# A change to a kernel

A Trainium2 kernel in raw Bass. Each change is traced through the code before it is run; then its result is given, and at the end why.

## The inputs

From the reference program:

~~~python
kernel_name = 'mk_conv_attn_hybrid_d4_conv_nhwc256_r4_a59cac'
~~~

The reference program's inputs, by name, type and shape:

~~~text
x: float32 [2, 16, 16, 64]
L0_conv_qkv_w: float32 [64, 192]
L0_conv_qkv_b: float32 [192]
L0_conv_rpb: float32 [8, 13, 13]
L0_conv_proj_w: float32 [64, 64]
L0_conv_proj_b: float32 [64]
L0_conv_g1_w: float32 [64, 16]
L0_conv_g1_b: float32 [16]
L0_conv_g2_w: float32 [16, 1]
L0_conv_g2_b: float32 [1]
L0_conv_ln_g: float32 [64]
L0_conv_ln_b: float32 [64]
L1_conv_gamma: float32 [64]
L1_conv_beta: float32 [64]
L1_conv_Wq: float32 [64, 64]
L1_conv_bq: float32 [64]
L1_conv_Wk: float32 [64, 64]
L1_conv_bk: float32 [64]
L1_conv_Wv: float32 [64, 64]
L1_conv_bv: float32 [64]
L1_conv_Wp: float32 [64, 64]
L1_conv_bp: float32 [64]
L2_attn_Wqkv: float32 [3, 64, 192]
L2_attn_Wproj: float32 [64, 64]
L2_attn_bproj: float32 [64]
L2_ffn_gate_w: float32 [64, 8]
L2_ffn_gate_b: float32 [8]
L2_ffn_W1: float32 [8, 64, 128]
L2_ffn_b1: float32 [8, 128]
L2_ffn_W2: float32 [8, 128, 64]
L2_ffn_b2: float32 [8, 64]
L3_attn_fc_w: float32 [64, 64]
L3_attn_fc_b: float32 [64]
L3_attn_score_w: float32 [64]
L3_ffn_U_i: float32 [64, 64]
L3_ffn_V_i: float32 [64, 64]
L3_ffn_b_i: float32 [64]
L3_ffn_U_f: float32 [64, 64]
L3_ffn_V_f: float32 [64, 64]
L3_ffn_b_f: float32 [64]
L3_ffn_U_c: float32 [64, 64]
L3_ffn_V_c: float32 [64, 64]
L3_ffn_b_c: float32 [64]
L3_ffn_U_o: float32 [64, 64]
L3_ffn_V_o: float32 [64, 64]
L3_ffn_b_o: float32 [64]
~~~

## The kernel

This version passes the check below. Parts that the changes do not touch are left out, as marked.

~~~python
from contextlib import ExitStack
import concourse.bass as bass
from concourse import mybir
F32 = mybir.dt.float32
BF16 = mybir.dt.bfloat16
F16 = mybir.dt.float16
U32 = mybir.dt.uint32
ALU = mybir.AluOpType
ACT = mybir.ActivationFunctionType
AX = mybir.AxisListType
P = 128
B, SIDE, C = 2, 16, 64
N = SIDE * SIDE
HALVES = N // P
HEADS, HD, K = 8, 8, 7
BAND = 11
KEYS = BAND * SIDE
KCH = KEYS // 2
KROW0 = (0, SIDE - BAND)
APAD, BPAD = 4, 9
AROWS, BCOLS = 2 * K - 1 + 2 * APAD, 2 * K - 1 + 2 * BPAD
E, HID = 8, 128
DIL = (1, 2, 3)
UP_FIRST = 5
PADT = 3
CHUNK = 8
STEPS_IN_BODY = 2 * CHUNK
HSCALE = 256.0
GATES = "gio"
CONST = dict(ident=P, centre=P, means=B, heads=HEADS)
BANDS = dict(band=HALVES * KEYS)
LATER = dict(group=P, eighths=B, dup0=P, diff=P, iota=E, onehot=E * P)
W0 = dict(q=P, k=P, v=P, g1=32, g2=P, proj0=C, proj1=C)
W1 = dict(q=P, k=P, v=P, p=P)
W2 = {f"{n}{d}": P for d in range(3) for n in "qkv"} | dict(proj=P)
W3 = dict(gate=E, b2=C, up=E * HID, down=E * C)
W4 = dict(fc=P, s0=P, s1=P)
W5 = {f"U{g}": P for g in GATES} | {f"V{g}": P for g in GATES} | {f"b{g}": P for g in GATES}
VEC = ["bq0", "bk0", "bv0_0", "bv0_1", "bp0", "g1b", "g2b", "lng", "lnb", "gamma", "beta", "bq1", "bk1", "bv1", "bp1",
       "bp2", "fcb"] + [f"b1_{e}" for e in range(E)]
VECS = {n: 1 for n in VEC} | dict(gateb=E)
def width(columns):
    return sum(columns.values())
def cols(tile, columns, name):
    at = 0
    for n, w in columns.items():
        if n == name:
            return tile[:, at:at + w]
        at += w
    raise KeyError(name)
def build(nc, x, const, bands, later, vec, positions, w0, w1, w2, w3, w4, w5, out):
    with ExitStack() as ctx:
        def sb(name, shape, dt=F32):
            return ctx.enter_context(nc.sbuf_tensor(name, shape, dt))
        semaphores = {}
        def on(name):
            if name not in semaphores:
                semaphores[name] = ctx.enter_context(nc.semaphore("s_" + name))
            return semaphores[name]
        bank = [ctx.enter_context(nc.psum_tensor(f"bank{i}", [P, 512], F32)) for i in range(8)]
        xtm = sb("xtm", [P, HALVES, B, C])
        cst, bnd, ltr = sb("cst", [P, width(CONST)]), sb("bnd", [P, width(BANDS)]), sb("ltr", [P, width(LATER)])
        vcs = sb("vcs", [P, width(VECS)])
        w0s, w1s, w2s = sb("w0s", [P, width(W0)]), sb("w1s", [P, width(W1)]), sb("w2s", [P, width(W2)])
        w3s, w4s, w5s = sb("w3s", [P, width(W3)]), sb("w4s", [P, width(W4)]), sb("w5s", [P, width(W5)])
        bias = sb("bias", [P, HALVES, HEADS, KEYS])
        def c(name):
            for tile, columns in ((cst, CONST), (bnd, BANDS), (ltr, LATER)):
                if name in columns:
                    return cols(tile, columns, name)
        def v(name):
            return cols(vcs, VECS, name)
        xf = sb("xf", [P, N])
        q0 = sb("q0", [P, B, N])
# ... lines 75 to 106 left out
        t1 = sb("t1", [P, N])
        x2 = sb("x2", [P, N])
        kp, vp = sb("kp", [P, 3, N + 2 * PADT]), sb("vp", [P, 3, N + 2 * PADT])
        qk = sb("qk", [P, 3, 3, N])
        le, le2, lw = (sb(n, [P, 3, 3, HALVES * B]) for n in ("le", "le2", "lw"))
        lmx, lsum, lrec = (sb(n, [P, 3, HALVES * B]) for n in ("lmx", "lsum", "lrec"))
        wb = sb("wb", [P, 3, 3, HALVES, P])
# ... lines 114 to 150 left out
        up_bank, weight_bank = (bank[0], bank[1], bank[5]), (bank[2], bank[3], bank[6])
        v2_bank = (bank[6], bank[7], bank[0])
        UNITS = [(b, qt, pair) for qt in range(HALVES) for b in range(B) for pair in range(HEADS // 2)]
        NU = len(UNITS)
# ... lines 155 to 157 left out
        def _(sp):
# ... lines 159 to 162 left out
            sp.dma_start(bias[:, 1], positions[:, 1]).then_inc(on("bias_in1"), 16)
            for w, name, dram in ((ltr, "later_in", later), (w1s, "w1_in", w1), (w2s, "w2_in", w2), (w3s, "w3_in", w3),
                                  (w5s, "w5_in", w5), (w4s, "w4_in", w4)):
                sp.dma_start(w[:], dram).then_inc(on(name), 16)
# ... lines 167 to 199 left out
            pool.tensor_copy(flat[:, 0], vsc[:]).then_inc(on("v_split"), 1)
            pool.wait_ge(on("v_split"), 2)
            pool.tensor_tensor(vr1[:], vsc[:], flat[:, 0], ALU.subtract).then_inc(on("v_split"), 1)
            pool.wait_ge(on("v_split"), 3)
            pool.tensor_copy(flat[:, 1], vr1[:]).then_inc(on("v_split"), 1)
            pool.wait_ge(on("v_split"), 4)
            pool.tensor_tensor(vr2[:], vr1[:], flat[:, 1], ALU.subtract).then_inc(on("v_split"), 1)
            pool.wait_ge(on("v_split"), 5)
            pool.tensor_copy(flat[:, 2], vr2[:]).then_inc(on("v_parts"), 1)
        @block.scalar
        def _(act):
            asked = [0]
            def ask_table(function):
                asked[0] += 1
                act.activation(junk[:, asked[0]:asked[0] + 1], epsc[:, 0:1], function).then_inc(on("table"), 1)
            act.dma_start(w0s[:], w0).then_inc(on("w0_in"), 16)
            act.dma_start(vcs[:], vec).then_inc(on("vec_in"), 16)
            act.dma_start(bias[:, 0], positions[:, 0]).then_inc(on("bias_in0"), 16)
            act.wait_ge(on("g1_mm"), 1)
            act.wait_ge(on("vec_in"), 16)
            act.activation(g1[:], bank[3][0:32, 0:N], ACT.Relu, bias=v("g1b")[0:32]).then_inc(on("g1_ready"), 1)
            act.wait_ge(on("vch_zero"), 1)
            act.wait_ge(on("v0_mm"), 4)
            act.activation(vch[:, :, :, 0:HD].rearrange("p a h d -> p (a h) d"),
                           bank[2][0:KCH, :].rearrange("p (a d) -> p a d", d=HD), ACT.Copy).then_inc(on("vch"), 1)
            act.wait_ge(on("g2_mm"), 1)
            act.wait_ge(on("g2bh"), 1)
            act.activation(gateh[:], bank[7][:, 0:N], ACT.Tanh, bias=g2bh[:], scale=0.5).then_inc(on("gateh"), 1)
            def numerators(u):
                act.wait_ge(on("neg_max"), 2 * u + 2)
                if u >= 5:
                    act.wait_ge(on("p_turned"), u - 4)
                for h in range(2):
                    k = 2 * u + h
                    act.activation(pr[:, u % 5, h], sc[:, u % 4, h], ACT.Exp, bias=nmx[:, k:k + 1], scale=-1.0,
                                   accum_out=sums[:, k:k + 1]).then_inc(on("p_ready"), 1)
            def turned_copy(u):
                act.wait_ge(on("p_turned"), u + 1)
                if u >= 3:
                    act.wait_ge(on("pv_mm"), u - 2)
                act.activation(pt[:, u % 3].rearrange("p a c -> p (a c)"), bank[4 + u % 2][0:KCH, :], ACT.Copy)\
                   .then_inc(on("pt_ready"), 1)
            for u in range(NU + 3):
                if u < NU:
                    numerators(u)
                if u >= 3:
                    turned_copy(u - 3)
            act.wait_ge(on("pv_mm"), NU)
            act.activation(of[:, 1], bank[7][:], ACT.Identity, bias=v("bv0_1")).then_inc(on("of1"), 1)
            def root(n):
                ask_table(ACT.Sqrt)
                act.wait_ge(on("dif_mm"), n)
                act.activation(sq[:], dif_bank[n][:, 0:N], ACT.Square).then_inc(on("squares"), 1)
                act.wait_ge(on("var_mm"), n)
                act.wait_ge(on("eps_set"), 2)
                act.activation(sd[:].rearrange("p h b -> p (h b)"), var_bank[n][:, 0:HALVES * B], ACT.Sqrt,
                               bias=epsc[:, 0:1]).then_inc(on("root"), 1)
            root(1)
            act.wait_ge(on("gvar"), 1)
            act.activation(gtm[:, 2:3], gtm[:, 1:2], ACT.Sqrt, scale=-1.0, bias=epsc[:, 1:2]).then_inc(on("gsd"), 1)
            act.wait_ge(on("k1_mm"), 1)
            act.activation(k1[:], bank[1][:, 0:N], ACT.Identity, bias=v("bk1")).then_inc(on("k1"), 1)
            act.wait_ge(on("v1_mm"), 1)
            act.activation(v1[:].rearrange("p a c -> p (a c)"), bank[6][:, 0:N], ACT.Copy).then_inc(on("v1"), 1)
            for u in range(4):
                act.wait_ge(on("neg_max1"), u + 1)
                act.activation(p1[:, u], bank[2 + u][:, 0:N], ACT.Exp, bias=nm1[:, u:u + 1], scale=-1.0,
                               accum_out=sm1[:, u:u + 1]).then_inc(on("p1_ready"), 1)
            act.wait_ge(on("p1_turned"), 4)
            act.activation(pt1[:, 1].rearrange("p a c -> p (a c)"), bank[0][:], ACT.Copy).then_inc(on("pt1_1"), 1)
            root(2)
            act.wait_ge(on("kpad_zero"), 1)
            act.wait_ge(on("vpad_zero"), 1)
            for d in range(3):
                act.wait_ge(on("qkv2_mm"), 2 * d + 1)
                act.activation(kp[:, d, PADT:PADT + N], bank[d][:, 0:N], ACT.Copy).then_inc(on("k2_ready"), 1)
            for d in range(3):
                act.wait_ge(on("qkv2_mm"), 7 + d)
                act.activation(vp[:, d, PADT:PADT + N], v2_bank[d][:, 0:N], ACT.Copy).then_inc(on("v2_ready"), 1)
            ask_table(ACT.Exp)
            act.wait_ge(on("shifted"), 1)
            act.activation(le2[:], le[:], ACT.Exp).then_inc(on("e2_ready"), 1)
            root(3)
            act.wait_ge(on("lg2"), 1)
            act.activation(eg[:], lg2[:], ACT.Exp).then_inc(on("eg"), 1)
            for e in range(E):
                act.wait_ge(on("up_mm"), e + 1)
                act.activation(hg[:, e], up_bank[e % 3][:], ACT.Gelu, bias=v(f"b1_{e}")).then_inc(on("gelu"), 1)
            act.wait_ge(on("cw_turned"), 1)
            act.activation(cwf[:], bank[4][0:E, 0:B * N], ACT.Copy).then_inc(on("cwf"), 1)
            root(4)
            ask_table(ACT.Sigmoid)
            act.wait_ge(on("fc_mm"), 1)
            act.activation(qt4[:], bank[2][:, 0:N], ACT.Tanh, bias=v("fcb")).then_inc(on("qt4"), 1)
            act.wait_ge(on("score_mm"), 1)
            act.activation(wsig[:], bank[3][:, 0:N], ACT.Sigmoid).then_inc(on("wsig"), 1)
            root(5)
            ask_table(ACT.Sigmoid)
            with act.Fori(0, N, STEPS_IN_BODY) as base:
                for u in range(STEPS_IN_BODY):
                    t, pre, at = base + u, (u // CHUNK) * 3, u % CHUNK
                    act.wait_ge(on("i_pre"), t + 1)
                    act.activation(gi[:], bank[pre + 1][:, at:at + 1], ACT.Sigmoid)
                    act.wait_ge(on("g_pre"), t + 1)
                    act.activation(gt, bank[pre][:, at:at + 1], ACT.Tanh).then_inc(on("gates"), 1)
                    act.wait_ge(on("o_pre"), t + 1)
                    act.wait_ge(on("hc_ready"), t + 1)
                    act.activation(go[:, u % 2:u % 2 + 1], bank[pre + 2][:, at:at + 1], ACT.Sigmoid)\
                       .then_inc(on("o_gate"), 1)
                    act.wait_ge(on("gates"), t + 1)
                    act.activation(tc, gt, ACT.Tanh, scale=gi[:], bias=hc[:]).then_inc(on("tanh_c"), 1)
        @block.tensor
        def _(pe):
            mm = pe.matmul
            def keep_clock(free_bank, n):
                for _ in range(n):
                    mm(free_bank[:], blank[:, 0:P], blank[:], start=True, stop=True, skip_group_check=True)
            pe.wait_ge(on("x_in"), 16 * HALVES)
            pe.wait_ge(on("const_in"), 16)
            for h in range(HALVES):
                pe.transpose(bank[7][:, h * P:(h + 1) * P], xtm[:, h].rearrange("p b c -> p (b c)"), ident)\
                  .then_inc(on("x_turned"), 1)
            pe.wait_ge(on("w0_in"), 16)
            pe.wait_ge(on("xf"), 1)
            mm(bank[0][:, 0:N], cols(w0s, W0, "q"), xf[:], start=True, stop=True).then_inc(on("q0_mm"), 1)
            mm(bank[1][:, 0:N], cols(w0s, W0, "k"), xf[:], start=True, stop=True).then_inc(on("k0_mm"), 1)
            mm(bank[3][0:32, 0:N], cols(w0s, W0, "g1"), xf[:], start=True, stop=True).then_inc(on("g1_mm"), 1)
            for qt in range(HALVES):
                for ch in range(2):
                    at = KROW0[qt] * SIDE + ch * KCH
                    mm(bank[2][0:KCH, (2 * qt + ch) * P:(2 * qt + ch + 1) * P], xf[:, at:at + KCH],
                       cols(w0s, W0, "v"), start=True, stop=True).then_inc(on("v0_mm"), 1)
            def scores(u):
                b, qt, pair = UNITS[u]
                at = KROW0[qt] * SIDE
                if u >= 4:
                    pe.wait_ge(on("neg_max"), 2 * (u - 3))
                else:
                    pe.wait_ge(on("km"), 2 * pair + 2)
                if u == 2:
                    pe.wait_ge(on("vch"), 1)
                mm(bank[u % 4][:, 0:2 * KEYS], q0[:, b, qt * P:(qt + 1) * P],
                   km[:, 2 * pair:2 * pair + 2, at:at + KEYS], start=True, stop=True).then_inc(on("s_mm"), 1)
            def turn(u):
                pe.wait_ge(on("normalised"), u + 1)
                if u >= 2:
                    pe.wait_ge(on("pt_ready"), u - 1)
                for h in range(2):
                    for ch in range(2):
                        m = pe.transpose(bank[4 + u % 2][0:KCH, (2 * h + ch) * P:(2 * h + ch + 1) * P],
                                         pr[:, u % 5, h, ch * KCH:(ch + 1) * KCH], ident)
                m.then_inc(on("p_turned"), 1)
            def values(u):
                b, qt, pair = UNITS[u]
                pe.wait_ge(on("pt_ready"), u + 1)
                for h in range(2):
                    g, j = divmod(2 * pair + h, 4)
                    for ch in range(2):
                        m = mm(bank[6 + g][32 * j:32 * (j + 1), (b * HALVES + qt) * P:(b * HALVES + qt + 1) * P],
                               vch[:, 2 * qt + ch, b * HEADS + 2 * pair + h], pt[:, u % 3, 2 * h + ch],
                               start=(ch == 0), stop=(ch == 1))
                m.then_inc(on("pv_mm"), 1)
            pe.wait_ge(on("q0"), B)
            for u in range(NU + 5):
                if u < NU:
                    scores(u)
                if u == 1:
                    pe.wait_ge(on("g1_ready"), 1)
                    mm(bank[7][:, 0:N], cols(w0s, W0, "g2")[0:32], g1[:], start=True, stop=True).then_inc(on("g2_mm"), 1)
                if 3 <= u < NU + 3:
                    turn(u - 3)
# ... lines 371 to 374 left out
            pe.wait_ge(on("blank_set"), 1)
            keep_clock(bank[4], 3)
            for g in range(2):
                pe.wait_ge(on(f"of{g}"), 1)
                for b in range(B):
                    m = mm(bank[1][b * C:(b + 1) * C, 0:N], cols(w0s, W0, f"proj{g}"), of[:, g, b * N:(b + 1) * N],
                           start=(g == 0), stop=(g == 1), skip_group_check=True)
            m.then_inc(on("proj0_mm"), 1)
            keep_clock(bank[4], 3)
            def b_part(parity, k):
                return mm(bank[3 * parity + k][:, 0:CHUNK], w5s[:, (6 + k) * P:(7 + k) * P], ones[:],
                          start=True, stop=False, skip_group_check=True)
            def norm(n, src):
                mm(dif_bank[n][:, 0:N], c("centre"), src, start=True, stop=True).then_inc(on("dif_mm"), 1)
                keep_clock(rs_bank[n], 2)
                if n < 5:
                    keep_clock(rs_bank[n], 1)
                else:
                    b_part(0, 0)
                pe.wait_ge(on("squares"), n)
                for h in range(HALVES):
                    m = mm(var_bank[n][:, h * B:(h + 1) * B], sq[:, h * P:(h + 1) * P], c("means"), start=True, stop=True)
                m.then_inc(on("var_mm"), 1)
                if n == 5:
                    b_part(0, 1)
                    b_part(0, 2)
                keep_clock(rs_bank[n], 3)
                pe.wait_ge(on("rs"), n)
                for h in range(HALVES):
                    m = pe.transpose(rs_bank[n][:, h * P:(h + 1) * P], rsw[:, h].rearrange("p b c -> p (b c)"), ident)
                m.then_inc(on("rs_mm"), 1)
                keep_clock(var_bank[n], 2)
            pe.wait_ge(on("y0"), 1)
            norm(1, y0[:])
            keep_clock(bank[1], 4)
            pe.wait_ge(on("later_in"), 16)
            pe.wait_ge(on("gst"), 1)
            mm(bank[2][:, 0:2], c("group"), gst[:], start=True, stop=True).then_inc(on("group_mm"), 1)
            keep_clock(bank[1], 7)
            pe.wait_ge(on("w1_in"), 16)
            pe.wait_ge(on("xn"), 1)
            mm(bank[0][:, 0:N], cols(w1s, W1, "q"), xn[:], start=True, stop=True).then_inc(on("q1_mm"), 1)
            mm(bank[1][:, 0:N], cols(w1s, W1, "k"), xn[:], start=True, stop=True).then_inc(on("k1_mm"), 1)
            for h in range(HALVES):
                m = mm(bank[6][:, h * P:(h + 1) * P], xn[:, h * P:(h + 1) * P], cols(w1s, W1, "v"),
                       start=True, stop=True)
            m.then_inc(on("v1_mm"), 1)
            pe.wait_ge(on("q1"), 1)
            pe.wait_ge(on("k1"), 1)
            for u in range(4):
                b, qt = u // 2, u % 2
                r = slice(b * C, (b + 1) * C)
                mm(bank[2 + u][:, 0:N], q1[r, qt * P:(qt + 1) * P], k1[r, :], start=True, stop=True)\
                    .then_inc(on("s1_mm"), 1)
            keep_clock(bank[1], 5)
            for u in range(4):
                b, qt = u // 2, u % 2
                pe.wait_ge(on("pn1"), u + 1)
                for ch in range(HALVES):
                    m = pe.transpose((bank[7] if b == 0 else bank[0])[:, ch * N + qt * P:ch * N + (qt + 1) * P],
                                     pn1[:, u, ch * P:(ch + 1) * P], ident)
                m.then_inc(on("p1_turned"), 1)
            pe.wait_ge(on("v1"), 1)
            keep_clock(bank[6], 3)
            for b in range(B):
                pe.wait_ge(on(f"pt1_{b}"), 1)
                for ch in range(HALVES):
                    m = mm(bank[1][b * C:(b + 1) * C, 0:N], v1[:, ch, b * C:(b + 1) * C], pt1[:, b, ch],
                           start=(ch == 0), stop=(ch == 1))
            m.then_inc(on("o1_mm"), 1)
            keep_clock(bank[6], 2)
            pe.wait_ge(on("o1"), 1)
            mm(bank[2][:, 0:N], cols(w1s, W1, "p"), o1[:], start=True, stop=True).then_inc(on("proj1_mm"), 1)
            keep_clock(bank[6], 2)
            pe.wait_ge(on("t1"), 1)
            norm(2, t1[:])
            pe.wait_ge(on("w2_in"), 16)
            pe.wait_ge(on("x2"), 1)
            for d in range(3):
                mm(bank[d][:, 0:N], cols(w2s, W2, f"k{d}"), x2[:], start=True, stop=True).then_inc(on("qkv2_mm"), 1)
                mm(bank[3 + d][:, 0:N], cols(w2s, W2, f"q{d}"), x2[:], start=True, stop=True).then_inc(on("qkv2_mm"), 1)
            for d in range(3):
                if d == 2:
                    pe.wait_ge(on("k2_ready"), 1)
                mm(v2_bank[d][:, 0:N], cols(w2s, W2, f"v{d}"), x2[:], start=True, stop=True).then_inc(on("qkv2_mm"), 1)
            pe.wait_ge(on("k2_ready"), 2)
            for n in range(9):
                pe.wait_ge(on("qk"), n + 1)
                for h in range(HALVES):
                    m = mm(bank[1][:, (n * HALVES + h) * B:(n * HALVES + h + 1) * B], qk[:, n // 3, n % 3, h * P:(h + 1) * P],
                           c("eighths"), start=True, stop=True)
            m.then_inc(on("logit_mm"), 1)
            keep_clock(bank[2], 8)
            for n in range(9):
                d, j = divmod(n, 3)
                pe.wait_ge(on("wb"), d + 1)
                if n >= 4:
                    pe.wait_ge(on("wv"), n - 3)
                for h in range(HALVES):
                    m = pe.transpose(bank[2 + n % 4][:, h * P:(h + 1) * P], wb[:, d, j, h], ident)
                m.then_inc(on("w_turned"), 1)
            for d in range(3):
                pe.wait_ge(on("wa"), d + 1)
                mm(bank[6][:, 0:N], cols(w2s, W2, "proj"), wa[:, d], start=(d == 0), stop=False)
                pe.wait_ge(on("wv"), 3 * d + 3)
                m = mm(bank[6][:, 0:N], cols(w2s, W2, "proj"), wv[:, d, 2], start=False, stop=(d == 2))
            m.then_inc(on("proj2_mm"), 1)
            keep_clock(bank[2], 2)
            pe.wait_ge(on("t2"), 1)
            norm(3, t2[:])
            pe.wait_ge(on("w3_in"), 16)
            pe.wait_ge(on("x3"), B)
            for h in range(HALVES):
                for b in range(B):
                    u = h * B + b
                    m = mm(bank[2][:, u * E:(u + 1) * E], x3[:, b, h * P:(h + 1) * P], cols(w3s, W3, "gate"),
                           start=True, stop=True)
            m.then_inc(on("gate_mm"), 1)
            def up(e):
                if e >= 3:
                    pe.wait_ge(on("gelu"), e - 2)
                mm(up_bank[e % 3][:], cols(w3s, W3, "up")[:, e * HID:(e + 1) * HID], x3[:].rearrange("p b n -> p (b n)"),
                   start=True, stop=True).then_inc(on("up_mm"), 1)
            def spread_weight(e):
                if e >= 3:
                    pe.wait_ge(on("weighted"), e - 2)
                mm(weight_bank[e % 3][:], oneh[:, e * P:(e + 1) * P], cwt[:], start=True, stop=True).then_inc(on("cw_mm"), 1)
            def down(e):
                pe.wait_ge(on("weighted"), e + 1)
                for b in range(B):
                    m = mm(bank[7][b * C:(b + 1) * C, 0:N], cols(w3s, W3, "down")[:, e * C:(e + 1) * C],
                           hw[:, e % 3, b * N:(b + 1) * N], start=(e == 0), stop=False, skip_group_check=True)
                m.then_inc(on("down_mm"), 1)
            for e in range(UP_FIRST):
                up(e)
            pe.wait_ge(on("idb_ready"), 1)
            pe.wait_ge(on("cw_parts"), 3)
            cwb = bank[3][:].bitcast(BF16)
            for h in range(HALVES):
                for b in range(B):
                    u, at = h * B + b, b * N + h * P
                    pe.transpose(cwb[0:3 * E, at:at + P], cwp[:, u].rearrange("p a e -> p (a e)"), idb[:])
                    m = pe.transpose(bank[4][0:E, at:at + P], cw[:, u], ident)
            m.then_inc(on("cw_turned"), 1)
            up(UP_FIRST)
            pe.wait_ge(on("cwt"), 1)
            pe.wait_ge(on("oneh_ready"), 1)
            spread_weight(0)
            for e in range(E):
                if e + 1 < E:
                    spread_weight(e + 1)
                if e + UP_FIRST + 1 < E:
                    up(e + UP_FIRST + 1)
                if e >= 1:
                    down(e - 1)
            pe.wait_ge(on("cwf"), 1)
            for b in range(B):
                mm(bank[7][b * C:(b + 1) * C, 0:N], cols(w3s, W3, "b2")[0:E], cwf[:, b * N:(b + 1) * N],
                   start=False, stop=False, skip_group_check=True)
            down(E - 1)
            pe.wait_ge(on("t3"), 1)
            norm(4, t3[:])
            pe.wait_ge(on("w4_in"), 16)
            pe.wait_ge(on("x4"), 1)
            mm(bank[2][:, 0:N], cols(w4s, W4, "fc"), x4[:], start=True, stop=True).then_inc(on("fc_mm"), 1)
            mm(bank[4][:, 0:N], c("dup0"), x4[:], start=True, stop=True)
            mm(bank[5][:, 0:N], c("diff"), x4[:], start=True, stop=True).then_inc(on("dup_mm"), 1)
            pe.wait_ge(on("sdf"), 1)
            pe.wait_ge(on("qt4"), 1)
            mm(bank[3][:, 0:N], sdf[:], qt4[:], start=True, stop=True).then_inc(on("score_mm"), 1)
            pe.wait_ge(on("w5_in"), 16)
            pe.wait_ge(on("ones_set"), 1)
            pe.wait_ge(on("t4"), 1)
            norm(5, t4[:])
            def x_part(parity, k, start):
                return mm(bank[3 * parity + k][:, 0:CHUNK], w5s[:, k * P:(k + 1) * P], x5[:, bass.ds(start, CHUNK)],
                          start=False, stop=False, skip_group_check=True)
            def recur(parity, k, at, parts, h):
                for weight in parts:
                    m = mm(bank[3 * parity + k][:, at:at + 1], weight, h, start=False, stop=False, skip_group_check=True)
                return m
            pe.wait_ge(on("v_parts"), 1)
            pe.wait_ge(on("v_lead"), 1)
            pe.wait_ge(on("x5"), 1)
            for k in (1, 0, 2):
                x_part(0, k, 0)
            with pe.Fori(0, N, STEPS_IN_BODY) as base:
                for u in range(STEPS_IN_BODY):
                    t, parity, at = base + u, u // CHUNK, u % CHUNK
                    pe.wait_ge(on("ha_ready"), t + 1)
                    for k in (1, 0, 2):
                        recur(parity, k, at, [vparts[:, a, k] for a in range(3)], ha[:])
                    pe.wait_ge(on("hb_ready"), t + 1)
                    recur(parity, 1, at, [vlead[:, 1]], hb[:]).then_inc(on("i_pre"), 1)
                    recur(parity, 0, at, [vlead[:, 0]], hb[:]).then_inc(on("g_pre"), 1)
                    recur(parity, 2, at, [vlead[:, 2]], hb[:]).then_inc(on("o_pre"), 1)
                    if at < 3:
                        b_part(1 - parity, at)
                    elif at < 6:
                        x_part(1 - parity, at - 3, base + (parity + 1) * CHUNK)
            pe.wait_ge(on("ysum"), 1)
            for h in range(HALVES):
                pe.transpose(bank[h][:, 0:P], ysum[:, h * P:(h + 1) * P], ident).then_inc(on("y_turned"), 1)
        @block.vector
        def _(dve):
            tt, ts, stt = dve.tensor_tensor, dve.tensor_scalar, dve.scalar_tensor_tensor
            links = [0]
            def link(ins):
                links[0] += 1
                ins.then_inc(on("dve_link"), 1)
                dve.wait_ge(on("dve_link"), links[0])
            dve.wait_ge(on("x_turned"), HALVES)
            dve.tensor_copy(xf[:], bank[7][:, 0:N]).then_inc(on("xf"), 1)
            dve.wait_ge(on("vec_in"), 16)
            ts(g2bh[:], v("g2b"), 0.5, None, ALU.mult).then_inc(on("g2bh"), 1)
            dve.wait_ge(on("q0_mm"), 1)
            dve.wait_ge(on("q0_zero"), 1)
            for b in range(B):
                r = slice(b * C, (b + 1) * C)
                ts(q0[r, b], bank[0][r, 0:N], v("bq0")[r], -(HD ** -0.5), ALU.add, ALU.mult).then_inc(on("q0"), 1)
            dve.wait_ge(on("k0_mm"), 1)
            link(ts(k0[:], bank[1][:, 0:N], v("bk0"), None, ALU.add))
            for h in range(HEADS):
                ts(km[:, h], k0[:], c("heads")[:, h:h + 1], None, ALU.mult).then_inc(on("km"), 1)
            def row_min(u):
                b, qt, pair = UNITS[u]
                dve.wait_ge(on("s_mm"), u + 1)
                dve.wait_ge(on("bias_ready"), qt * HEADS + 2 * pair + 2)
                if u >= 4:
                    dve.wait_ge(on("p_ready"), 2 * (u - 3))
                for h in range(2):
                    k = 2 * u + h
                    dve.tensor_tensor_reduce(sc[:, u % 4, h], bank[u % 4][:, h * KEYS:(h + 1) * KEYS],
                                             bias[:, qt, 2 * pair + h], 1.0, 3.0e38, ALU.add, ALU.min,
                                             nmx[:, k:k + 1]).then_inc(on("neg_max"), 1)
            def normalise(u):
                k = 2 * u
                dve.wait_ge(on("p_ready"), k + 2)
                link(dve.reciprocal(rsum[:, k:k + 2], sums[:, k:k + 2]))
                for h in range(2):
                    m = ts(pr[:, u % 5, h], pr[:, u % 5, h], rsum[:, k + h:k + h + 1], None, ALU.mult)
                m.then_inc(on("normalised"), 1)
            for u in range(NU + 1):
                if u < NU:
                    row_min(u)
                if u >= 1:
                    normalise(u - 1)
# ... lines 622 to 629 left out
            def norm(n, dst, done):
# ... lines 631 to 633 left out
                link(dve.reciprocal(rs[:], sd[:]))
                dve.tensor_copy(rsw[:], rs[:][:, :, :, None].broadcast_to([P, HALVES, B, C])).then_inc(on("rs"), 1)
                dve.wait_ge(on("rs_mm"), n)
                dve.wait_ge(on("dif"), n)
                if n == 3:
                    dve.wait_ge(on("x3_zero"), 1)
                    for b in range(B):
                        r = slice(b * C, (b + 1) * C)
                        tt(dst[r, b], dif[r, :], rs_bank[n][r, 0:N], ALU.mult).then_inc(on(done), 1)
                else:
                    tt(dst, dif[:], rs_bank[n][:, 0:N], ALU.mult).then_inc(on(done), 1)
            norm(1, lno[:], "lno")
            dve.wait_ge(on("lno"), 1)
            ts(t0[:], lno[:], v("lng"), v("lnb"), ALU.mult, ALU.add).then_inc(on("t0"), 1)
            dve.wait_ge(on("t0"), 1)
            link(dve.bn_stats(st6[:], t0[:]))
            link(dve.bn_aggr(st2[:], st6[:]))
            dve.tensor_copy(gst[:, 0:1], st2[:, 0:1]).then_inc(on("gst_mean"), 1)
            stt(out=gst[:, 1:2], in0=st2[:, 0:1], scalar=st2[:, 0:1], in1=st2[:, 1:2], op0=ALU.mult, op1=ALU.add)\
                .then_inc(on("gst"), 1)
            dve.wait_ge(on("group_mm"), 1)
            link(dve.tensor_copy(gtm[:, 6:8], bank[2][:, 0:2]))
            stt(out=gtm[:, 1:2], in0=gtm[:, 6:7], scalar=gtm[:, 6:7], in1=gtm[:, 7:8], op0=ALU.mult, op1=ALU.subtract)\
                .then_inc(on("gvar"), 1)
            dve.wait_ge(on("gsd"), 1)
            link(dve.reciprocal(gtm[:, 3:4], gtm[:, 2:3]))
            link(tt(gtm[:, 4:5], gtm[:, 3:4], v("gamma"), ALU.mult))
            link(ts(lno[:], t0[:], gtm[:, 6:7], gtm[:, 4:5], ALU.subtract, ALU.mult))
            ts(xn[:], lno[:], v("beta"), None, ALU.add).then_inc(on("xn"), 1)
            dve.wait_ge(on("q1_mm"), 1)
            ts(q1[:], bank[0][:, 0:N], v("bq1"), -(C ** -0.5), ALU.add, ALU.mult).then_inc(on("q1"), 1)
            for u in range(4):
                dve.wait_ge(on("s1_mm"), u + 1)
                dve.tensor_reduce(nm1[:, u:u + 1], bank[2 + u][:, 0:N], AX.X, ALU.min).then_inc(on("neg_max1"), 1)
            for u in range(5):
                if u < 4:
                    dve.wait_ge(on("p1_ready"), u + 1)
                    dve.reciprocal(rm1[:, u:u + 1], sm1[:, u:u + 1]).then_inc(on("rm1"), 1)
                if u >= 1:
                    dve.wait_ge(on("rm1"), u)
                    ts(pn1[:, u - 1], p1[:, u - 1], rm1[:, u - 1:u], None, ALU.mult).then_inc(on("pn1"), 1)
            dve.wait_ge(on("p1_turned"), 2)
            dve.tensor_copy(pt1[:, 0].rearrange("p a c -> p (a c)"), bank[7][:]).then_inc(on("pt1_0"), 1)
            dve.wait_ge(on("o1_mm"), 1)
            ts(o1[:], bank[1][:, 0:N], v("bv1"), None, ALU.add).then_inc(on("o1"), 1)
            dve.wait_ge(on("proj1_mm"), 1)
            stt(out=t1[:], in0=bank[2][:, 0:N], scalar=v("bp1"), in1=xn[:], op0=ALU.add, op1=ALU.add)\
                .then_inc(on("t1"), 1)
            norm(2, x2[:], "x2")
            for d in range(3):
                dve.wait_ge(on("k2_ready"), d + 1)
                dve.wait_ge(on("qkv2_mm"), 2 * d + 2)
                for j in range(3):
                    s = PADT + (j - 1) * DIL[d]
                    tt(qk[:, d, j], bank[3 + d][:, 0:N], kp[:, d, s:s + N], ALU.mult).then_inc(on("qk"), 1)
            logits = bank[1][:, 0:9 * HALVES * B].rearrange("p (d j x) -> p d j x", d=3, j=3)
            dve.wait_ge(on("logit_mm"), 1)
            link(dve.tensor_reduce(lmx[:], logits.rearrange("p d j x -> p d x j"), AX.X, ALU.max))
            tt(le[:], logits, lmx[:][:, :, None, :].broadcast_to([P, 3, 3, HALVES * B]), ALU.subtract)\
                .then_inc(on("shifted"), 1)
            dve.wait_ge(on("e2_ready"), 1)
            link(dve.tensor_reduce(lsum[:], le2[:].rearrange("p d j x -> p d x j"), AX.X, ALU.add))
            link(dve.reciprocal(lrec[:], lsum[:]))
            for d in range(3):
                stt(out=lw[:, d], in0=le2[:, d], scalar=1.0 / len(DIL),
                    in1=lrec[:, d, None, :].broadcast_to([P, 3, HALVES * B]), op0=ALU.mult, op1=ALU.mult)\
                    .then_inc(on("lw"), 1)
            for d in range(3):
                dve.wait_ge(on("lw"), d + 1)
                dve.tensor_copy(wb[:, d].rearrange("p j h (b c) -> p (j h b) c", b=B),
                                lw[:, d].rearrange("p j x -> p (j x)")[:, :, None].broadcast_to([P, 3 * HALVES * B, C]))\
                   .then_inc(on("wb"), 1)
            def weighted_value(n):
                d, j = divmod(n, 3)
                s = PADT + (j - 1) * DIL[d]
                dve.wait_ge(on("w_turned"), n + 1)
                dve.wait_ge(on("v2_ready"), 3)
                tt(wv[:, d, j], bank[2 + n % 4][:, 0:N], vp[:, d, s:s + N], ALU.mult).then_inc(on("wv"), 1)
            def sum_two(d):
                dve.wait_ge(on("wv"), 3 * d + 2)
                tt(wa[:, d], wv[:, d, 0], wv[:, d, 1], ALU.add).then_inc(on("wa"), 1)
            for n in range(9):
                weighted_value(n)
                if n % 3 == 2:
                    sum_two(n // 3)
            dve.wait_ge(on("proj2_mm"), 1)
            stt(out=t2[:], in0=bank[6][:, 0:N], scalar=v("bp2"), in1=t1[:], op0=ALU.add, op1=ALU.add)\
                .then_inc(on("t2"), 1)
            norm(3, x3[:], "x3")
            dve.wait_ge(on("gate_mm"), 1)
            link(tt(lg[:], bank[2][:, 0:4 * E].rearrange("p (u e) -> p u e", e=E),
               v("gateb")[:, None, :].broadcast_to([P, 4, E]), ALU.add))
            link(dve.tensor_reduce(mg[:], lg[:], AX.X, ALU.max))
            tt(lg2[:], lg[:], mg[:][:, :, None].broadcast_to([P, 4, E]), ALU.subtract).then_inc(on("lg2"), 1)
            dve.wait_ge(on("eg"), 1)
            link(dve.tensor_reduce(sg[:], eg[:], AX.X, ALU.add))
            link(dve.reciprocal(rg[:], sg[:]))
            link(tt(pg3[:], eg[:], rg[:][:, :, None].broadcast_to([P, 4, E]), ALU.mult))
            for u in range(4):
                dve.max(top[:, u], pg3[:, u]).then_inc(on("top"), 1)
            for u in range(4):
                dve.wait_ge(on("top"), u + 1)
                m = dve.max_index(topi[:, u], top[:, u], pg3[:, u])
            link(m)
            link(dve.tensor_copy(topf[:], topi[:, :, 0:2]))
            for k, dst in ((0, ca), (1, cb)):
                tt(dst[:], c("iota")[:, None, :].broadcast_to([P, 4, E]), topf[:, :, k:k + 1].broadcast_to([P, 4, E]),
                   ALU.is_equal).then_inc(on("picked"), 1)
            for k, dst in ((0, ca), (1, cb)):
                dve.wait_ge(on("picked"), k + 1)
                m = tt(dst[:], dst[:], top[:, :, k:k + 1].broadcast_to([P, 4, E]), ALU.mult)
            link(m)
            link(tt(cw[:], ca[:], cb[:], ALU.add))
            dve.tensor_copy(cwp[:, :, 0], cw[:]).then_inc(on("cw_parts"), 1)
            dve.wait_ge(on("cw_parts"), 1)
            link(tt(cr1[:], cw[:], cwp[:, :, 0], ALU.subtract))
            dve.tensor_copy(cwp[:, :, 1], cr1[:]).then_inc(on("cw_parts"), 1)
            dve.wait_ge(on("cw_parts"), 2)
            link(tt(cr2[:], cr1[:], cwp[:, :, 1], ALU.subtract))
            dve.tensor_copy(cwp[:, :, 2], cr2[:]).then_inc(on("cw_parts"), 1)
            dve.wait_ge(on("cw_turned"), 1)
            dve.tensor_copy(cwt[:], bank[3][:].bitcast(BF16)[0:3 * E, 0:B * N]).then_inc(on("cwt"), 1)
            for e in range(E):
                dve.wait_ge(on("gelu"), e + 1)
                dve.wait_ge(on("cw_mm"), e + 1)
                if e >= 3:
                    dve.wait_ge(on("down_mm"), e - 2)
                tt(hw[:, e % 3], hg[:, e], weight_bank[e % 3][:], ALU.mult).then_inc(on("weighted"), 1)
            dve.wait_ge(on("down_mm"), E)
            tt(t3[:], bank[7][:, 0:N], t2[:], ALU.add).then_inc(on("t3"), 1)
            norm(4, x4[:], "x4")
            dve.wait_ge(on("w4_in"), 16)
            tt(sdf[:], cols(w4s, W4, "s1"), cols(w4s, W4, "s0"), ALU.subtract).then_inc(on("sdf"), 1)
            dve.wait_ge(on("dup_mm"), 1)
            tt(cc2[:], bank[4][:, 0:N], t3[:], ALU.add).then_inc(on("cc"), 1)
            dve.wait_ge(on("wsig"), 1)
            tt(cc[:], bank[5][:, 0:N], wsig[:], ALU.mult).then_inc(on("cc"), 1)
            dve.wait_ge(on("cc"), 2)
            tt(t4[:], cc[:], cc2[:], ALU.add).then_inc(on("t4"), 1)
            dve.memset(hc[:], 0.0).then_inc(on("hc_ready"), 1)
            dve.memset(ha[:], 0.0).then_inc(on("ha_ready"), 1)
            dve.memset(hb[:], 0.0).then_inc(on("hb_ready"), 1)
            dve.wait_ge(on("x5_zero"), 1)
            norm(5, x5[:, 0:N], "x5")
            with dve.Fori(0, N, STEPS_IN_BODY) as base:
                for u in range(STEPS_IN_BODY):
                    t, o = base + u, go[:, u % 2:u % 2 + 1]
                    dve.wait_ge(on("o_gate"), t + 1)
                    ts(gos[:], o, HSCALE, None, ALU.mult)
                    dve.wait_ge(on("tanh_c"), t + 1)
                    stt(out=ha[:], in0=tc, scalar=HSCALE, in1=o, op0=ALU.mult, op1=ALU.mult).then_inc(on("ha_ready"), 1)
                    stt(out=cell[:], in0=gt, scalar=gi[:], in1=hc[:], op0=ALU.mult, op1=ALU.add)
                    dve.wait_ge(on("ha_ready"), t + 2)
# ... lines 787 to 796 left out
def constants(np):
# ... lines 798 to 811 left out
    out["iota"] = np.tile(np.arange(E), (P, 1))
# ... lines 813 to 826 left out
def kernel(**inputs):
# ... lines 828 to 831 left out
    def blocks(w):
        k, m = w.shape
        out = np.zeros((2 * k, 2 * m), w.dtype)
        out[:k, :m] = w
        out[k:, m:] = w
        return out
    def rows(w):
        return np.concatenate([w, np.zeros((P - w.shape[0], w.shape[1]), w.dtype)])
    def both(x):
        return rows(np.tile(x.reshape(-1, 1), (2, 1)))
    def spread(x):
        x = x.reshape(4, HD, -1)
        return np.pad(x, ((0, 0), (0, 32 - HD), (0, 0))).reshape(P, -1)
    def pack(columns, parts):
        return np.ascontiguousarray(np.concatenate([parts[n] for n in columns], axis=1))
# ... lines 847 to 850 left out
    s = np.tile(a["L3_attn_score_w"].reshape(C, 1), (1, C))
    qkv = L0["qkv_w"]
    wqkv = a["L2_attn_Wqkv"]
    parts = {
        "w0": pack(W0, dict(q=blocks(qkv[:, :C]), k=blocks(qkv[:, C:2 * C]), v=blocks(qkv[:, 2 * C:]),
                            g1=blocks(L0["g1_w"]), g2=rows(blocks(np.tile(L0["g2_w"], (1, C)))),
                            proj0=spread(L0["proj_w"][:P // 4]), proj1=spread(L0["proj_w"][P // 4:]))),
        "w1": pack(W1, dict(q=blocks(L1["Wq"]), k=blocks(L1["Wk"]), v=blocks(L1["Wv"]), p=blocks(L1["Wp"]))),
        "w2": pack(W2, {f"{n}{d}": blocks(wqkv[d][:, i * C:(i + 1) * C]) for d in range(3) for i, n in enumerate("qkv")}
                   | dict(proj=blocks(a["L2_attn_Wproj"]))),
        "w3": pack(W3, dict(gate=np.tile(a["L2_ffn_gate_w"], (2, 1)), b2=rows(a["L2_ffn_b2"]),
                            up=np.tile(a["L2_ffn_W1"].transpose(1, 0, 2).reshape(C, E * HID), (2, 1)),
# ... lines 863 to 867 left out
    parts["w5"] = pack(W5, {f"U{g}": blocks(F3[f"U_{n}"]) for g, n in lstm.items()}
                       | {f"V{g}": blocks(F3[f"V_{n}"]) for g, n in lstm.items()}
                       | {f"b{g}": rows(np.tile(F3[f"b_{n}"].reshape(1, C), (1, 2))) for g, n in lstm.items()})
# ... lines 871 to 876 left out
    vec["gateb"] = np.tile(a["L2_ffn_gate_b"].reshape(1, E), (P, 1))
# ... lines 878 to 888 left out
    args = [nc.dram_tensor(f"in_{n}", parts[n].shape, mybir.dt.from_np(parts[n].dtype), kind="ExternalInput").ap()
            for n in order]
    args.append(nc.dram_tensor("out_y", (B, N, C), F32, kind="ExternalOutput").ap())
# ... lines 892 to 895 left out
~~~

## The check

Each version is built for the chip and then run in the instruction-level simulator with its race detector on. The run must end, and the outputs must be finite and agree with the reference within bounds. A version can fail by a data race, a semaphore race, a deadlock, NaN or inf, wrong values, a read of memory that it has not written, or a refusal by the build. The simulator fills memory that was never written with NaN and refuses most reads of bytes that still belong to an earlier tile. The race detector takes semaphore waits and drains, with what follows from them, as order. Queue order serves between TensorE's matmuls and transposes, except in the row-tile case below; on another engine it does not order a compute instruction's write after an earlier compute instruction's read, whatever the distance. It also counts as data races, when nothing orders them, two engines on one PSUM bank and 32-partition quadrant, reads included; two matmuls from different row tiles of one tiling mode into one bank and quadrant; and two Pool instructions in which different Q7 cores both read or both write the same 16 partitions, the cores being counted from each operand's start partition. A wait on an engine's compute instruction covers its earlier compute instructions. Most reads of SBUF or PSUM bytes last written under another tensor's name are refused, padding included.

## Change 1, to the kernel above

~~~diff
--- before.py
+++ after.py
@@ -273,12 +273,12 @@
             for d in range(3):
                 act.wait_ge(on("qkv2_mm"), 2 * d + 1)
                 act.activation(kp[:, d, PADT:PADT + N], bank[d][:, 0:N], ACT.Copy).then_inc(on("k2_ready"), 1)
+            ask_table(ACT.Exp)
+            act.wait_ge(on("shifted"), 1)
+            act.activation(le2[:], le[:], ACT.Exp).then_inc(on("e2_ready"), 1)
             for d in range(3):
                 act.wait_ge(on("qkv2_mm"), 7 + d)
                 act.activation(vp[:, d, PADT:PADT + N], v2_bank[d][:, 0:N], ACT.Copy).then_inc(on("v2_ready"), 1)
-            ask_table(ACT.Exp)
-            act.wait_ge(on("shifted"), 1)
-            act.activation(le2[:], le[:], ACT.Exp).then_inc(on("e2_ready"), 1)
             root(3)
             act.wait_ge(on("lg2"), 1)
             act.activation(eg[:], lg2[:], ACT.Exp).then_inc(on("eg"), 1)
@@ -453,10 +453,6 @@
             for d in range(3):
                 mm(bank[d][:, 0:N], cols(w2s, W2, f"k{d}"), x2[:], start=True, stop=True).then_inc(on("qkv2_mm"), 1)
                 mm(bank[3 + d][:, 0:N], cols(w2s, W2, f"q{d}"), x2[:], start=True, stop=True).then_inc(on("qkv2_mm"), 1)
-            for d in range(3):
-                if d == 2:
-                    pe.wait_ge(on("k2_ready"), 1)
-                mm(v2_bank[d][:, 0:N], cols(w2s, W2, f"v{d}"), x2[:], start=True, stop=True).then_inc(on("qkv2_mm"), 1)
             pe.wait_ge(on("k2_ready"), 2)
             for n in range(9):
                 pe.wait_ge(on("qk"), n + 1)
@@ -464,7 +460,9 @@
                     m = mm(bank[1][:, (n * HALVES + h) * B:(n * HALVES + h + 1) * B], qk[:, n // 3, n % 3, h * P:(h + 1) * P],
                            c("eighths"), start=True, stop=True)
             m.then_inc(on("logit_mm"), 1)
-            keep_clock(bank[2], 8)
+            for d in range(3):
+                mm(v2_bank[d][:, 0:N], cols(w2s, W2, f"v{d}"), x2[:], start=True, stop=True).then_inc(on("qkv2_mm"), 1)
+            keep_clock(bank[2], 3)
             for n in range(9):
                 d, j = divmod(n, 3)
                 pe.wait_ge(on("wb"), d + 1)
@@ -542,6 +540,7 @@
             pe.wait_ge(on("sdf"), 1)
             pe.wait_ge(on("qt4"), 1)
             mm(bank[3][:, 0:N], sdf[:], qt4[:], start=True, stop=True).then_inc(on("score_mm"), 1)
+            keep_clock(bank[7], 4)
             pe.wait_ge(on("w5_in"), 16)
             pe.wait_ge(on("ones_set"), 1)
             pe.wait_ge(on("t4"), 1)
@@ -707,7 +706,7 @@
                 d, j = divmod(n, 3)
                 s = PADT + (j - 1) * DIL[d]
                 dve.wait_ge(on("w_turned"), n + 1)
-                dve.wait_ge(on("v2_ready"), 3)
+                dve.wait_ge(on("v2_ready"), d + 1)
                 tt(wv[:, d, j], bank[2 + n % 4][:, 0:N], vp[:, d, s:s + N], ALU.mult).then_inc(on("wv"), 1)
             def sum_two(d):
                 dve.wait_ge(on("wv"), 3 * d + 2)
~~~

### Trace

1. The diff, in order.
 - ACT: the `le2` Exp block (`ask_table(ACT.Exp)`, wait `shifted` 1, inc `e2_ready`) moves ahead of the three `vp` copies (wait `qkv2_mm` 7+d, banks 6, 7, 0, inc `v2_ready`).
 - PE: the three v matmuls leave their place before the logits, with the wait `k2_ready` 1.
 - PE: they reappear after `logit_mm`; `keep_clock(bank[2], 8)` becomes 3.
 - PE: `keep_clock(bank[7], 4)` is added after `score_mm`.
 - DVE: `v2_ready` 3 becomes `d + 1` in `weighted_value`.

2. Does the ACT/PE/DVE cycle close? PE issues k and q for d=0..2, giving `qkv2_mm` 6. ACT needs 1, 3, 5 for the `kp` copies and reaches `k2_ready` 3. DVE needs `k2_ready` d+1 and `qkv2_mm` 2, 4, 6, then gives `qk` 9. PE waits `k2_ready` 2 and `qk` 1..9, then increments `logit_mm`. DVE writes `le`, incrementing `shifted`. ACT's wait is then met without any v matmul. PE goes on to v without waiting on ACT, giving 7, 8, 9. ACT then finishes its copies, `v2_ready` 3. DVE's `e2_ready` wait comes before its first `v2_ready` wait, and ACT's order matches. No cycle.

3. Semaphore values: `qkv2_mm` still counts only PE matmuls, six k/q and then three v, so 7+d means v matmul d. `e2_ready`, `shifted` and `v2_ready` each have one incrementing engine. The number and order of `ask_table` calls is unchanged: Sqrt for root(2), Exp, Sqrt for root(3), so the `junk` columns are the same.

4. v matmul d=2 writes bank 0, which ACT reads in `kp` d=0. The wait `k2_ready` 1 is gone; `pe.wait_ge(on("k2_ready"), 2)` now stands ahead of the moved loop and covers it. Further, `qk` 9 implies `k2_ready` 3.

5. v matmuls d=0, 1 write banks 6 and 7. Bank 7's `pt1_0` copy and bank 0's `pt1_1` copy were waited on before `o1_mm`. Bank 6's v1 read was waited on with `v1`. The bank lists for norm(2) are left out, but its reads of dif, variance and rs all precede `x2`: `root` feeds `sd`, `rs`, `rs_mm`, and DVE waits `dif` before the product. PE waits `x2` before this section. Closed for every choice of banks.

6. Concurrent readers while v matmuls run: DVE reads `logits` in bank 1 only, and its bank 3..5 reads ended with `qk` 9. The `keep_clock(bank[2], 3)` writes bank 2, whose ACT reader `kp` d=2 is covered by `qk` 9. Transpose n=0 then overwrites bank 2 in PE order, and DVE reads it only after `w_turned` 1.

7. DVE, n=0: d=0, wait `v2_ready` 1, read `vp[:, 0, 2:258]`. The data columns 3..258 come from ACT's copy; column 2 is padding. Who wrote the padding? ACT waits `vpad_zero` before its `kp` copies, so the `v2_ready` increment follows that wait. n=4: d=1, count 2, `s`=3. n=8: d=2, count 3, `s`=3+3=6, columns 6..261, the last of N+6=262. ACT may write `vp[:, 1]` while DVE reads `vp[:, 0]`: disjoint columns.

8. Does the weaker wait expose a bank? PE's projection starts bank 6 with `wa[:, 0]` after `wa` 1. That needs `wv` 2, whose producers waited `v2_ready` 1, so ACT's read of bank 6 is complete. ACT may still be reading bank 7 or 0 then; transposes use `2 + n % 4`, banks 2..5, and the projection uses only 6. No overlap.

9. norm(3) may use bank 7 or 0 (its lists are left out). It follows `t2`, after `proj2_mm`, after `wv` 9, which implies `v2_ready` 3. All v banks are drained. ACT's `root(3)` follows its own copies and precedes nothing needed earlier.

10. v operands: `x2` has the printed writer norm(2), and `w2s` is loaded once under `w2_in`. The later reads see the same bytes; `t2` is written only after `proj2_mm`. K=128 and 256 columns fit a bank.

11. `keep_clock(bank[7], 4)`: bank 7's expert sum is read by `tt(t3[:], bank[7]...)`, and PE waited `t3` before norm(4). Any norm(4) use of bank 7 was read before `x4`, also waited on. Concurrent readers are DVE on banks 4 and 5 and ACT on 2 and 3. Does it destroy anything wanted? norm(5) begins its products with `start=True`, its transposes overwrite, and the recurrence's matmuls use `3 * parity + k`, banks 0..5. `blank` was awaited through `blank_set`. The 512 fp32 output is exactly one bank, and the operands span all 128 rows, so no row-tile split arises.

12. Weighing: the order of writers and readers is kept, values are unchanged, and no wait turned circular. The riskiest new access is the projection's write to bank 6 beside ACT's delayed `vp` copies, closed by `pe.wait_ge(on("wa"), d + 1)` through `wv` and `v2_ready`. The forecast is a pass.

Verdict before the run: it passes the check (chance of passing: 95 in 100).

### Result

The version passed the check.

## Why change 1 passed

A near version failed with a data race:

~~~text
PsumBankConflict: PSUM bank conflict (core 0): Activation READ(bank2) and the earlier PE WRITE(bank2) both use PSUM bank 2, partitions 0-31, and nothing orders them: the earlier instruction is PE instruction #249 and engine Activation is only synchronized with PE instructions through #240.
Prior Instruction I-857 :  PE Matmult out=[dt.float32@bank2_set:[[512, 128], [1, 512]]] in=[dt.bfloat16@blank_set:[[512, 128], [1, 512]], dt.bfloat16@blank_set:[[512, 128], [1, 128]]] start_tensor_calc=True stop_tensor_calc=True tile_size=(128, 128) tile_position=(0, 0) 
[cut]
~~~

From that version to this one (the hunks that bear on the fault; 3 others are left out):

~~~diff
--- before.py
+++ after.py
@@ -464,7 +460,8 @@
                     m = mm(bank[1][:, (n * HALVES + h) * B:(n * HALVES + h + 1) * B], qk[:, n // 3, n % 3, h * P:(h + 1) * P],
                            c("eighths"), start=True, stop=True)
-                if n == 8:
-                    m.then_inc(on("logit_mm"), 1)
-                keep_clock(bank[2], 8 if n == 8 else n % 2)
+            m.then_inc(on("logit_mm"), 1)
+            for d in range(3):
+                mm(v2_bank[d][:, 0:N], cols(w2s, W2, f"v{d}"), x2[:], start=True, stop=True).then_inc(on("qkv2_mm"), 1)
+            keep_clock(bank[2], 3)
             for n in range(9):
                 d, j = divmod(n, 3)
~~~

The weakest place is `keep_clock(bank[2], 3)`. It writes bank 2, which ACT reads in the `kp` copy for d=2, and `pe.wait_ge(on("k2_ready"), 2)` covers only banks 0 and 1. The cover comes from `pe.wait_ge(on("qk"), n + 1)` at n=8: `qk` 7 to 9 follow DVE's `dve.wait_ge(on("k2_ready"), d + 1)` with d=2, hence `k2_ready` 3.

The near version ran `keep_clock(bank[2], 8 if n == 8 else n % 2)` inside the loop. At n=1 PE had only `qk` 2, which carries `k2_ready` 1, plus its own wait for 2. At n=3 and n=5 the carried count is still at most 2, so nothing orders a bank 2 write against the third copy. The message shows a PE Matmult from `blank_set` into `bank2_set` against an ACT read of bank 2, likely that copy; which n it was is not printed. The rule, two engines on one bank and quadrant without order, comes from the message and the Trainium skill's PSUM page.

The moved v matmul into bank 0 is covered by `k2_ready` 2. The narrower `v2_ready` wait matches the one `vp[:, d]` that each product reads.

On a chip. No chip run of this version is shown, and a pass in the simulator leaves that open.

The trace in hindsight. The forecast was right. Step 6 decided it: `keep_clock(bank[2], 3)` is covered for `kp` d=2 by `qk` 9, the order the near version lacked. Step 12 ranked the bank 6 projection as riskiest, though the near run broke on bank 2.

Step 8 is false in "ACT may still be reading bank 7 or 0 then". The transposes of all nine trips precede the projection, and those at n=8 wait `wv` 5. That product has n=4, d=1, and waited `v2_ready` 2, so bank 7 is drained and only bank 0 may still be read. Step 11 is also false in naming ACT on bank 2 as a concurrent reader: PE waits `qt4` 1 before the score matmul, so ACT's bank 2 read is complete and only its bank 3 read may be open. The conclusion on bank 7 stands.

Steps 5, 9 and 11 reason about norm's bank lists, which are left out, from the printed waits. The pass settles those doubts for the simulator only.

To carry over. When clock-keeping matmuls or moved matmuls write a PSUM bank that another engine copies out, find the wait on PE that implies that bank's own copy is complete. At each loop trip recount which copy the semaphore value covers, here `qk` n+1 against `k2_ready` d+1.
